# A change to a kernel

A Trainium2 kernel in Tile for eight cores. Each change is traced through the code before it is run; then its result is given, and at the end why.

## The inputs

From the reference program:

~~~python
kernel_name = 'mk_adj_resnorm_d4_adj_r2_e2d566'
~~~

The reference program's inputs, by name, type and shape, before any split over the cores:

~~~text
x: bfloat16 [4096, 128]
adj: bfloat16 [4096, 4096]
L0_gnn_W_in: bfloat16 [128, 128]
L0_gnn_W_out: bfloat16 [128, 128]
L1_gnn_t: bfloat16 [1]
L1_gnn_alpha: bfloat16 [1]
L1_gnn_W: bfloat16 [128, 128]
L1_gnn_b: bfloat16 [128]
L2_gnn_W0: bfloat16 [3, 128, 128]
L2_gnn_b0: bfloat16 [128]
L2_gnn_W1: bfloat16 [3, 128, 128]
L2_gnn_b1: bfloat16 [128]
L3_gnn_beta1: bfloat16 [1]
L3_gnn_beta2: bfloat16 [1]
~~~

## The kernel

This version passes the check below.

~~~python
from concourse import mybir
import concourse.bass as bass
from concourse.masks import make_identity
F32 = mybir.dt.float32
BF = mybir.dt.bfloat16
OP = mybir.AluOpType
ACT = mybir.ActivationFunctionType
AX = mybir.AxisListType
NC = 8
N = 4096
R = N // NC
H = 128
NT = R // 128
EPS = 1e-5
SHIFT = 20.0
BETA_MAX = 18.0
def input_shard_spec():
    return {"adj": (("core_a", "core_b", "hbm"), None)}
def kernel(tc, ins, outs):
    nc = tc.nc
    with tc.sbuf_pool(name="persist", bufs=1) as sb, tc.sbuf_pool(name="work", bufs=4) as wk, \
            tc.psum_pool(name="psum", bufs=1) as ps:
        _body(tc, nc, ins, outs, sb, wk, ps)
def wave(gens):
    for g in gens:
        for _ in g:
            pass
def _body(tc, nc, ins, outs, sb, wk, ps):
    ps2 = tc.psum_pool(name="psum_small", bufs=1)
    psq = ps2.__enter__()
    adj, x = ins["adj"], ins["x"]
    ve, ac, pe, gp = nc.vector, nc.scalar, nc.tensor, nc.gpsimd
    def acc(name, dt=F32, w=512):
        return ps.tile([128, w], dt, name=name, tag="acc", bufs=4)
    def pq_(name, dt=F32, w=512):
        return psq.tile([128, w], dt, name=name, tag="pq", bufs=2)
    def tp_(name, dt=BF, w=512):
        return psq.tile([128, w], dt, name=name, tag="tp", bufs=2)
    A = [sb.tile([128, NT, R], BF, name=f"A{c}") for c in range(NC)]
    AT = sb.tile([128, NT, NC, R], BF, name="AT")
    X0 = sb.tile([128, NC, NT, H], BF, name="X0")
    xo = sb.tile([128, NT, H], BF, name="xo")
    ident = sb.tile([128, 128], BF, name="ident")
    make_identity(nc, ident[:])
    for c in range(NC):
        if c == 1:
            pid = nc.sync.partition_id()
            nc.sync.dma_start(out=xo[:], in_=x[bass.ds(pid * R, R), :].rearrange("(p t) f -> p t f", t=NT))
        nc.sync.dma_start(out=A[c][:],
                          in_=adj[:, c * R:(c + 1) * R].rearrange("(p t) j -> p t j", t=NT))
    nc.sync.dma_start(out=X0[:], in_=x.rearrange("(c p t) f -> p c t f", c=NC, t=NT))
    def wload(name, ap):
        w = sb.tile([128, H], BF, name=name)
        nc.sync.dma_start(out=w[:], in_=ap)
        return w
    Win = wload("Win", ins["L0_gnn_W_in"][:, :])
    Wout = wload("Wout", ins["L0_gnn_W_out"][:, :])
    W1n = wload("W1n", ins["L1_gnn_W"][:, :])
    sc = sb.tile([128, 3], BF, name="sc")
    for i, nm in enumerate(["L1_gnn_alpha", "L3_gnn_beta1", "L3_gnn_beta2"]):
        nc.sync.dma_start(out=sc[:, i:i + 1], in_=ins[nm][:].unsqueeze(0).to_broadcast([128, 1]))
    b1bc = wload("b1bc", ins["L1_gnn_b"][:].unsqueeze(0).to_broadcast([128, H]))
    Wc = [[wload(f"Wc{l}{k}", ins[f"L2_gnn_W{l}"][k, :, :]) for k in range(3)] for l in range(2)]
    cb = []
    for l in range(2):
        t = sb.tile([1, H], BF, name=f"cb{l}")
        nc.sync.dma_start(out=t[:], in_=ins[f"L2_gnn_b{l}"][:].unsqueeze(0))
        cb.append(t)
    onesrow = sb.tile([1, 128], BF, name="onesrow")
    ve.memset(onesrow[:], 1.0)
    mhalf = sb.tile([128, 2], F32, name="mhalf")
    gp.memset(mhalf[:], -0.5)
    def gbuf(name):
        return [sb.tile([128, NC, 258], BF, name=f"{name}{q}") for q in range(NT)]
    ga, gb_, gc = (gbuf(n) for n in ("ga", "gb", "gc"))
    G1, G2, GT, GH, GT2 = ([g[:, :, 0:H] for g in l] for l in (ga, gb_, gc, ga, gb_))
    GA = [[g[:] for g in l] for l in (gc, ga)]
    FO = [g[:, :, 0:2 * H].rearrange("p c (t f) -> p c t f", t=2) for g in gb_[:2]]
    PA = sb.tile([128, NC, R + 8], BF, name="PA")
    RA = sb.tile([128, NC, R + 8], BF, name="RA")
    nsem = 1 + 4 * 8
    with tc.collective(replica_groups=[list(range(NC))],
                       shared_outs=[g[:] for g in ga + gb_ + gc + [RA]], sems=nsem) as cc:
        semi = iter(cc.sems)
        def send(dst, src):
            s = next(semi)
            inc = cc.remote_dma_broadcast_einops(dst, src, remote_sem=s, repeat="R p f -> S p R f")
            cc.wait_inc(s, inc, acquire=[dst])
        rs = sb.tile([128, NT, NC], F32, name="rs")
        with tc.manual_schedule(engines={mybir.EngineType.PE, mybir.EngineType.DVE, mybir.EngineType.Activation}):
            for c in range(NC):
                for t in range(NT):
                    pt = (tp_ if t % 2 else pq_)(f"pt{c}_{t}", BF)
                    for it in range(NT):
                        pe.transpose(pt[:, it * 128:(it + 1) * 128], A[c][:, it, t:R:NT], ident[:])
                    csl = PA[:, c, R + 2 * t:R + 2 * t + 2].bitcast(F32)
                    if t % 2:
                        ac.activation(AT[:, t, c, :], pt[:], ACT.Copy, accum_out=csl)
                    else:
                        ve.tensor_scalar(AT[:, t, c, :], pt[:], 1.0, None, op0=OP.mult, op1=OP.add, accum_out=csl)
                pp = acc(f"pp{c}")
                for it in range(NT):
                    pe.matmul(pp[:], lhsT=xo[:, it, :], rhs=A[c][:, it, :], start=it == 0, stop=it == NT - 1)
                ac.activation(PA[:, c, 0:R], pp[:], ACT.Copy)
                for t in range(NT):
                    junk = wk.tile([128, R], BF, name="junk", bufs=2)
                    ve.tensor_scalar(junk[:], A[c][:, t, :], 1.0, None, op0=OP.mult, op1=OP.add,
                                     accum_out=rs[:, t, c:c + 1])
        s = next(semi)
        inc = cc.remote_dma_broadcast_einops(RA[:], PA[:], remote_sem=s, rearrange="R p S f -> S p R f")
        cc.wait_inc(s, inc, acquire=[RA[:]])
        scf = sb.tile([128, 3], F32, name="scf")
        ve.tensor_copy(out=scf[:], in_=sc[:])
        alpha = scf[:, 0:1]
        om_alpha = sb.tile([128, 1], F32, name="om_alpha")
        ve.tensor_scalar(om_alpha[:], alpha, -1.0, 1.0, op0=OP.mult, op1=OP.add)
        deg = sb.tile([128, NT], F32, name="deg")
        ve.tensor_reduce(deg[:], rs[:], axis=AX.X, op=OP.add)
        def guarded_recip(dst, d, cmp, tag):
            z = wk.tile([128, NT], F32, name=f"z{tag}")
            ve.tensor_scalar(z[:], d, 0.0, None, op0=cmp)
            u = wk.tile([128, NT], F32, name=f"u{tag}")
            if cmp == OP.is_le:
                ve.scalar_tensor_tensor(u[:], d, 0.0, z[:], op0=OP.max, op1=OP.add)
            else:
                ve.tensor_tensor(u[:], d, z[:], op=OP.add)
            ve.reciprocal(dst, u[:])
            return z
        rrow = sb.tile([128, NT], F32, name="rrow")
        guarded_recip(rrow[:], deg[:], OP.is_le, "r")
        inv1 = sb.tile([128, NT], F32, name="inv1")
        od = sb.tile([128, NT], F32, name="od")
        ve.tensor_scalar(od[:], deg[:], alpha, om_alpha[:], op0=OP.mult, op1=OP.add)
        z1 = guarded_recip(inv1[:], od[:], OP.is_equal, "o")
        ve.tensor_scalar(z1[:], z1[:], -1.0, 1.0, op0=OP.mult, op1=OP.add)
        ve.tensor_tensor(inv1[:], inv1[:], z1[:], op=OP.mult)
        cdeg = sb.tile([128, NT], F32, name="cdeg")
        ve.tensor_reduce(cdeg[:], RA[:, :, R:R + 8].bitcast(F32).rearrange("p r t -> p t r"), axis=AX.X, op=OP.add)
        rcol = sb.tile([128, NT], F32, name="rcol")
        guarded_recip(rcol[:], cdeg[:], OP.is_le, "c")
        def ln_stats(v):
            st = wk.tile([128, 6], F32, name="st")
            ve.bn_stats(st[:], v)
            yield
            mv = wk.tile([128, 2], F32, name="mv")
            ve.bn_aggr(mv[:], st[:])
            yield mv
        def layernorm(v, dst):
            mv = yield from _last(ln_stats(v))
            va = wk.tile([128, 1], F32, name="va")
            ve.tensor_scalar(va[:], mv[:, 1:2], EPS, None, op0=OP.add)
            yield
            rstd = wk.tile([128, 1], F32, name="rstd")
            gp.tensor_tensor(rstd[:], va[:], mhalf[:, 0:1], op=OP.pow)
            yield
            ve.tensor_scalar(dst, v, mv[:, 0:1], rstd[:], op0=OP.subtract, op1=OP.mult)
        def _last(g):
            r = None
            for r in g:
                yield
            return r
        def transposed(dst, src, scale=None, bank=None):
            p = tp_("tp", BF, 128)[:, 0:128] if bank is None else bank[:, 256:320].bitcast(BF)
            pe.transpose(p, src, ident[:])
            if scale is None:
                ac.activation(dst, p, ACT.Copy)
            else:
                ac.activation(dst, p, ACT.Copy, scale=scale)
        X1 = sb.tile([128, NT, H], BF, name="X1")
        X1T = sb.tile([128, NT, 128], BF, name="X1T")
        W1T = sb.tile([128, H], BF, name="W1T")
        def l0(it):
            yp = acc(f"yp{it}")
            for k in range(32):
                q, c = divmod(k, NC)
                pe.matmul(yp[:, 0:128], lhsT=X0[:, c, q, :], rhs=AT[:, q, c, it * 128:(it + 1) * 128],
                          start=k == 0, stop=k == 31)
            yT = wk.tile([128, 128], BF, name="yT")
            ac.activation(yT[:], yp[:, 0:128], ACT.Copy)
            yield
            p1 = pq_("p1")
            pe.matmul(p1[:, 0:128], lhsT=yT[:], rhs=Win[:], start=True, stop=True)
            v = wk.tile([128, H], F32, name="v0")
            ve.scalar_tensor_tensor(v[:], p1[:, 0:128], rrow[:, it:it + 1], xo[:, it, :], op0=OP.mult, op1=OP.add)
            yield
            p2 = pq_("p2")
            for r in range(NC):
                pe.matmul(p2[:, 0:128], lhsT=RA[:, r, it:R:NT], rhs=Wout[:], start=r == 0, stop=r == NC - 1)
            v2 = wk.tile([128, H], F32, name="v2")
            ve.scalar_tensor_tensor(v2[:], p2[:, 0:128], rcol[:, it:it + 1], v[:], op0=OP.mult, op1=OP.add)
            yield
            yield from layernorm(v2[:], X1[:, it, :])
            send(G1[it], X1[:, it, :])
            yield
            transposed(X1T[:, it, :], X1[:, it, :], om_alpha[:])
        transposed(W1T[:], W1n[:])
        wave([l0(it) for it in range(NT)])
        def prod(G, tag, feat_major, emit):
            p = [acc(f"{tag}{it}") for it in range(NT)]
            def mm(it, q):
                for c in range(NC):
                    a = AT[:, q, c, it * 128:(it + 1) * 128]
                    g = G[q][:, c, :]
                    pe.matmul(p[it][:, 0:128], lhsT=g if feat_major else a, rhs=a if feat_major else g,
                              start=(q, c) == (0, 0), stop=(q, c) == (NT - 1, NC - 1))
            early = [2, 2, 2, 1]
            for q in range(2):
                for it in range(NT):
                    if q < early[it]:
                        mm(it, q)
            def one(it):
                for q in range(early[it], NT):
                    mm(it, q)
                yield from emit(it, p[it])
            wave([one(it) for it in range(NT)])
        X2 = sb.tile([128, NT, H], BF, name="X2")
        X2T = sb.tile([128, NT, 128], BF, name="X2T")
        def emit1(it, p):
            y = wk.tile([128, 128], BF, name="y1")
            ve.tensor_scalar(y[:], p[:, 0:128], alpha, None, op0=OP.mult)
            yield
            pq = pq_("pq1")
            pe.matmul(pq[:, 0:128], lhsT=X1T[:, it, :], rhs=W1T[:], start=True, stop=False)
            pe.matmul(pq[:, 0:128], lhsT=y[:], rhs=W1T[:], start=False, stop=True)
            v = wk.tile([128, H], F32, name="v0")
            ve.scalar_tensor_tensor(v[:], pq[:, 0:128], inv1[:, it:it + 1], b1bc[:], op0=OP.mult, op1=OP.add)
            yield
            v2 = wk.tile([128, H], F32, name="v2")
            ve.scalar_tensor_tensor(v2[:], v[:], 0.0, X1[:, it, :], op0=OP.max, op1=OP.add)
            yield
            yield from layernorm(v2[:], X2[:, it, :])
            send(G2[it], X2[:, it, :])
            yield
            transposed(X2T[:, it, :], X2[:, it, :])
        prod(G1, "a1_", True, emit1)
        Hh = sb.tile([128, NT, H], BF, name="Hh")
        HhT = sb.tile([128, NT, 128], BF, name="HhT")
        def cheb(l, Gin, Gt, xT, tail, mid=None):
            T1 = sb.tile([128, NT, H], BF, name=f"T1_{l}")
            T1T = sb.tile([128, NT, 128], BF, name=f"T1T_{l}")
            def emit_a(it, p):
                ve.tensor_copy(out=T1[:, it, :], in_=p[:, 0:128])
                send(Gt[it], T1[:, it, :])
                yield
                transposed(T1T[:, it, :], T1[:, it, :])
            prod(Gin, f"ca{l}_", False, emit_a)
            if mid:
                mid()
            def emit_b(it, p):
                pq = pq_("pqc")
                pe.matmul(pq[:, 0:128], lhsT=onesrow[:], rhs=cb[l][:], start=True, stop=False)
                pe.matmul(pq[:, 0:128], lhsT=xT[:, it, :], rhs=Wc[l][0][:], start=False, stop=False)
                pe.matmul(pq[:, 0:128], lhsT=T1T[:, it, :], rhs=Wc[l][1][:], start=False, stop=False)
                t2 = wk.tile([128, 128], BF, name="t2")
                ve.scalar_tensor_tensor(t2[:], p[:, 0:128], 2.0, xT[:, it, :], op0=OP.mult, op1=OP.subtract)
                yield
                pe.matmul(pq[:, 0:128], lhsT=t2[:], rhs=Wc[l][2][:], start=False, stop=True)
                m = wk.tile([128, H], F32, name="em")
                ac.activation(m[:], pq[:, 0:128], ACT.Relu, scale=-1.0)
                e = wk.tile([128, H], F32, name="ee")
                ac.activation(e[:], m[:], ACT.Exp, scale=-1.0)
                yield from tail(it, pq[:, 0:128], e, p)
            prod(Gt, f"cb{l}_", True, emit_b)
        def tail_h(it, pq, e, p):
            r = wk.tile([128, H], F32, name="er")
            ve.tensor_scalar(r[:], pq, 0.0, -1.0, op0=OP.max, op1=OP.add)
            yield
            ve.tensor_tensor(Hh[:, it, :], e[:], r[:], op=OP.add)
            send(GH[it], Hh[:, it, :])
            yield
            transposed(HhT[:, it, :], Hh[:, it, :])
        XN = [sb.tile([128, NT, 258], BF, name=f"XN{l}") for l in range(2)]
        XB = [sb.tile([128, NT, 128], BF, name=f"XB{l}") for l in range(2)]
        shift = sb.tile([128, 1], F32, name="shift")
        gp.memset(shift[:], -SHIFT)
        for l in range(2):
            gp.memset(XN[l][:, :, 256:258], 1.0)
        def attn_send(l, it, xn, bank):
            transposed(XN[l][:, it, 0:128], xn, bank=bank)
            send(GA[l][it], XN[l][:, it, :])
            ve.tensor_scalar(XB[l][:, it, :], XN[l][:, it, 0:128], scf[:, 1 + l:2 + l], None, op0=OP.mult)
        def tail_x3(it, pq, e, p):
            r = wk.tile([128, H], F32, name="er")
            ve.scalar_tensor_tensor(r[:], pq, 0.0, X2[:, it, :], op0=OP.max, op1=OP.add)
            yield
            v = wk.tile([128, H], F32, name="v2")
            ve.tensor_tensor(v[:], r[:], e[:], op=OP.add)
            yield
            mv = yield from _last(ln_stats(v[:]))
            ab = wk.tile([128, 2], F32, name="ab")
            ve.tensor_scalar(ab[:, 0:1], mv[:, 1:2], EPS, None, op0=OP.add)
            hv = wk.tile([128, 1], F32, name="hv")
            ve.tensor_scalar(hv[:], mv[:, 1:2], float(H), None, op0=OP.mult)
            yield
            ve.scalar_tensor_tensor(ab[:, 1:2], ab[:, 0:1], 1e-24, hv[:], op0=OP.mult, op1=OP.max)
            rs2 = wk.tile([128, 2], F32, name="rs2")
            gp.tensor_tensor(rs2[:], ab[:], mhalf[:], op=OP.pow)
            yield
            xn = wk.tile([128, H], BF, name="xn")
            ve.tensor_scalar(xn[:], v[:], mv[:, 0:1], rs2[:, 1:2], op0=OP.subtract, op1=OP.mult)
            ve.tensor_scalar(XN[0][:, it, 128:256], v[:], mv[:, 0:1], rs2[:, 0:1], op0=OP.subtract, op1=OP.mult)
            yield
            attn_send(0, it, xn[:], p)
        def masks():
            for g in range(NC):
                q, c = g // 2, 4 * (g % 2)
                ve.tensor_scalar(A[g][:], AT[:, q, c:c + 4, :], 0.0, 1e-30, op0=OP.is_gt, op1=OP.max)
        cheb(0, G2, GT, X2T, tail_h, masks)
        cheb(1, GH, GT2, HhT, tail_x3)
        X4 = sb.tile([128, NT, H], BF, name="X4")
        ps2.__exit__(None, None, None)
        ps3 = tc.psum_pool(name="psum_scores", bufs=1, reuse_waits="tile")
        pss = ps3.__enter__()
        def attn(l, tail, lag=2):
            for h in range(2):
                po = [acc(f"po{l}_{2 * h + u}") for u in range(2)]
                Ps = {}
                def score(g):
                    q, c = g // 2, 4 * (g % 2)
                    s_ = pss.tile([128, 4, 256], F32, name="s", tag="s", bufs=2)
                    for k in range(4):
                        pe.matmul(s_[:, k, :], lhsT=GA[l][q][:, c + k, 0:128], rhs=XB[l][:, 2 * h:2 * h + 2, :],
                                  start=True, stop=True)
                    e = wk.tile([128, 4, 256], BF, name="e", bufs=3)
                    ac.activation(e[:], s_[:], ACT.Exp, bias=shift[:])
                    P = wk.tile([128, 4, 256], BF, name="P", bufs=4)
                    ve.tensor_tensor(P[:], e[:], A[g][:, :, 256 * h:256 * (h + 1)], op=OP.min)
                    Ps[g] = P
                def pv(g, u):
                    q, c = g // 2, 4 * (g % 2)
                    for k in range(4):
                        pe.matmul(po[u][:, 0:129], lhsT=Ps[g][:, k, 128 * u:128 * (u + 1)],
                                  rhs=GA[l][q][:, c + k, 128:257], start=g == 0 and k == 0, stop=g == 7 and k == 3)
                for g in range(8):
                    score(g)
                    if g >= lag:
                        pv(g - lag, 0)
                        pv(g - lag, 1)
                def one(u):
                    for g in range(8 - lag, 8):
                        pv(g, u)
                    rz = wk.tile([128, 1], F32, name="rz")
                    ve.reciprocal(rz[:], po[u][:, 128:129])
                    yield
                    yield from tail(2 * h + u, po[u], rz[:])
                wave([one(u) for u in range(2)])
        def tail_a(it, p, rz):
            dst = XN[1][:, it, 128:256]
            y = wk.tile([128, H], F32, name="ya")
            ac.activation(y[:], p[:, 0:128], ACT.Copy, scale=rz)
            yield
            ve.scalar_tensor_tensor(dst, y[:], 0.3, y[:], op0=OP.mult, op1=OP.max)
            yield
            sq = wk.tile([128, H], F32, name="sq")
            ss = wk.tile([128, 1], F32, name="ss")
            ac.activation(sq[:], dst, ACT.Square, accum_out=ss[:])
            yield
            ve.tensor_scalar(ss[:], ss[:], 1e-24, None, op0=OP.max)
            rn = wk.tile([128, 1], F32, name="rn")
            gp.tensor_tensor(rn[:], ss[:], mhalf[:, 0:1], op=OP.pow)
            yield
            xn = wk.tile([128, H], BF, name="xn")
            ve.tensor_scalar(xn[:], dst, rn[:], None, op0=OP.mult)
            yield
            attn_send(1, it, xn[:], p)
        def tail_b(it, p, rz):
            h = wk.tile([128, H], F32, name="v0")
            y = wk.tile([128, H], F32, name="ya")
            ac.activation(y[:], p[:, 0:128], ACT.Copy, scale=rz)
            yield
            ve.scalar_tensor_tensor(h[:], y[:], 0.3, y[:], op0=OP.mult, op1=OP.max)
            yield
            v2 = wk.tile([128, H], F32, name="v2")
            ve.tensor_tensor(v2[:], h[:], XN[0][:, it, 128:256], op=OP.add)
            yield
            yield from layernorm(v2[:], X4[:, it, :])
            h, u = divmod(it, 2)
            send(FO[h][:, :, u, :], X4[:, it, :])
            if u == 1:
                nc.sync.dma_start(
                    out=outs[0].rearrange("(c p t) f -> p c t f", c=NC, t=NT)[:, :, 2 * h:2 * h + 2, :], in_=FO[h])
        attn(0, tail_a)
        attn(1, tail_b)
    ps3.__exit__(None, None, None)
~~~

## The check

Each version is built for the chip and then run in the instruction-level simulator with its race detector on. The run must end, and the outputs must be finite and agree with the reference within bounds. A version can fail by a data race, a semaphore race, a deadlock, NaN or inf, wrong values, a read of memory that it has not written, or a refusal by the build. The simulator fills memory that was never written with NaN and refuses most reads of bytes that still belong to an earlier tile. Tile gives a tile its slot at its first write; tiles of one tag take their slots in the order in which the code first writes them, while other ready work may be reordered; a deadlock over slots is found when the kernel is built.

## Change 1, to the kernel above

~~~diff
--- before.py
+++ after.py
@@ -147,11 +147,8 @@
             yield mv
         def layernorm(v, dst):
             mv = yield from _last(ln_stats(v))
-            va = wk.tile([128, 1], F32, name="va")
-            ve.tensor_scalar(va[:], mv[:, 1:2], EPS, None, op0=OP.add)
-            yield
             rstd = wk.tile([128, 1], F32, name="rstd")
-            gp.tensor_tensor(rstd[:], va[:], mhalf[:, 0:1], op=OP.pow)
+            gp.tensor_scalar(rstd[:], mv[:, 1:2], EPS, -0.5, op0=OP.add, op1=OP.pow)
             yield
             ve.tensor_scalar(dst, v, mv[:, 0:1], rstd[:], op0=OP.subtract, op1=OP.mult)
         def _last(g):
~~~

### Trace

1. The diff has one hunk, inside `layernorm`. It removes the tile `va` (tag "va", pool `wk`, [128,1] F32), its `ve.tensor_scalar` add of `EPS`, and one `yield`. It replaces `gp.tensor_tensor(rstd[:], va[:], mhalf[:, 0:1], op=OP.pow)` by `gp.tensor_scalar(rstd[:], mv[:, 1:2], EPS, -0.5, op0=OP.add, op1=OP.pow)`. Tags "mv" and "rstd" remain; no PSUM bank, collective semaphore or loop bound changes.

2. Is any use of `va` left? Printed uses were the allocation, the add and the pow, all in the hunk. `tail_x3` has its own `ab`, and `tail_a` uses `ss`. No dangling name remains. The work pool loses one tag of four small slots, so space can only shrink.

3. Who writes `mv[:, 1:2]` before the new read? `ln_stats` runs `ve.bn_stats(st[:], v)`, then `ve.bn_aggr(mv[:], st[:])`, then `yield mv`. `_last` loops `for r in g: yield` and returns the last r. First item: r = None from the bare `yield`; second item: r = mv; then `return r`. So `mv` in `layernorm` is the tile, and `bn_aggr` fills both columns, mean and variance. Bytes 4 to 7 of each partition's row are written before the Pool instruction is issued.

4. Is the Vector write to Pool read ordered? Formerly the Pool read `va`, written by Vector; now it reads `mv`, also written by Vector. Both are pool tiles, and the dependency is tracked from tile accesses, so a wait on `bn_aggr` goes on the Pool instruction. The call sites of `layernorm` are `l0`, `emit1` and `tail_b`. The `manual_schedule` block closes after the `junk` loop, before all three, so none of them lies in it.

5. Can a later `mv` overwrite a slot the Pool still reads? Pool `wk` has bufs=4, so the fifth `mv`, the first of `emit1`, takes the slot of `l0(0)`. The accessors of the old tile are `bn_aggr`, the new Pool read and the final `ve.tensor_scalar(dst, v, mv[:, 0:1], rstd[:], ...)`. The release depends on all accessors, and the final Vector op itself needs `rstd`, hence the Pool result. A middle trip, `l0(2)`, holds slot 2; the last, `tail_b` with it=3, frees by the same chain.

6. Could slots now deadlock? The order per call is st, mv, rstd where it was st, mv, va, rstd. `rstd` of one call is released after that call's final Vector op, which waits on nothing from a later call. Four slots against sequential `wave` iteration give no cycle. The dropped `yield` does not interleave anything, since `wave` runs each generator to its end with `for _ in g: pass`.

7. Is the instruction legal on Pool? Input and output are SBUF, F32, [128,1] on both sides, starting at byte offsets 4 and 0 of their tiles, both multiples of 4. No PSUM operand appears, so the Trainium skill's GPSIMD page, which bars that engine from PSUM, is not offended. The scalars `EPS` and -0.5 are fp32 immediates. The ALU op pow already runs on this engine in `tensor_tensor`; two-op `tensor_scalar` with immediates is used on Vector as `-1.0, 1.0, op0=OP.mult, op1=OP.add`. That the Pool form accepts `pow` as second op the Trainium skill does not say; this stays a residual risk, with no printed line against it.

8. Does Pool read stale partitions of another core? Each Q7 core works on its own 16 partitions elementwise, input and output on partitions 0 to 127 alike, and the producer is Vector. The GPSIMD page's warning about consecutive Pool instructions concerns partitions written by another core in the preceding Pool instruction; here there is no Pool producer.

9. Are the values equal? Before: (var + 1e-5) written to F32, then raised to `mhalf` = -0.5. Now: op0 adds 1e-5, op1 raises to -0.5, in that operand order. With var = 1.0 both give about 0.999995; with var = 0 both give about 316.2, finite. A reversed pow, (-0.5)^x, would need a reverse flag, and none is set. `mhalf` stays used in `tail_x3` and `tail_a`.

10. Weighing: the riskiest new access is the Pool read of `mv[:, 1:2]`, closed by `ve.bn_aggr(mv[:], st[:])` and tracked tile dependencies. The only open doubt is a refusal of `pow` in the Pool `tensor_scalar`. The forecast is that the version passes.

Verdict before the run: it passes the check (chance of passing: 85 in 100).

### Result

The version was refused by the build.

~~~text
AssertionError: tensor_scalar on nc.gpsimd: op0=add and op1=pow must each be one of bypass, add, subtract, mult, max, min, is_equal, is_gt, is_ge, is_le, is_lt, the Pool engine's TENSOR_SCALAR op set (neuron-cc: NCC_IXCG966 "Instruction engine check failed (Pool)"; a bit-vector op pair is a Vector-engine-only form there, NCC_IBIR766). not_equal and the bit-vector ops run on nc.vector.tensor_scalar; divide, pow, mod and abs_max on neither engine's tensor_scalar
~~~

## Trying a fix

The build refuses `gp.tensor_scalar(rstd[:], mv[:, 1:2], EPS, -0.5, op0=OP.add, op1=OP.pow)`, the line the change added in `layernorm`. The message's Pool set contains op0=add but not op1=pow, and it says that pow is in neither engine's `tensor_scalar`, so moving the line to `ve` would not help. Steps 7 and 10 named this doubt and set it aside. A repair can supply pow through `gp.tensor_tensor` with `mhalf`, as `tail_x3` and `tail_a` do, and keep `va` and its Vector add out. A Pool `tensor_scalar` with only the add can write `rstd`, which the pow then updates in place. No other printed `tensor_scalar` uses pow.

~~~diff
--- before.py
+++ after.py
@@ -149,5 +149,6 @@
             mv = yield from _last(ln_stats(v))
             rstd = wk.tile([128, 1], F32, name="rstd")
-            gp.tensor_scalar(rstd[:], mv[:, 1:2], EPS, -0.5, op0=OP.add, op1=OP.pow)
+            gp.tensor_scalar(rstd[:], mv[:, 1:2], EPS, None, op0=OP.add)
+            gp.tensor_tensor(rstd[:], rstd[:], mhalf[:, 0:1], op=OP.pow)
             yield
             ve.tensor_scalar(dst, v, mv[:, 0:1], rstd[:], op0=OP.subtract, op1=OP.mult)
~~~

The add is in the quoted Pool set, and the pow returns to the form that passed before. Both instructions cover partitions 0 to 127, so each Pool core reads only what it wrote itself, and the tile dependency orders them. The sum is still rounded to F32 before the pow. No tile or semaphore is added. The small remaining risk is a rule on the in-place Pool operand or on the None scalar. Chance of passing: 93 in 100.

The patched version passed the check.

The run confirms that the build takes both Pool forms and that the values stay within bounds; the patched version was not run on a chip. The patch cures the fault for the check. It gives up the single fused instruction, while `va`, its Vector add and its `yield` stay out. The forecast's "reads only what it wrote itself" is false for the add: `ve.bn_aggr` on Vector writes `mv[:, 1:2]`.

## Why change 1 failed

The rule is a build check, stated in the message: both ops of a `tensor_scalar` on `nc.gpsimd` have to belong to the set allowed for that instruction on that engine. One op outside it is enough for the build to refuse the instruction. Before the change, `layernorm` had its add in a Vector `tensor_scalar` and took the power in `gp.tensor_tensor` with `mhalf`, a form outside this rule.

On a chip. The build refuses this version, so no program exists and nothing reaches a chip.

The trace in hindsight. Step 7 reached the deciding line and passed over it: "this stays a residual risk, with no printed line against it". Just before that it had leaned on pow running in `tensor_tensor` and on Vector's two-op form with `-1.0, 1.0`. Neither is evidence: the first is another instruction, the second another engine with `mult` and `add`.

The printed code gave a hint, though no proof. Every `OP.pow` in the passing kernel, in `layernorm`, `tail_x3` and `tail_a`, is a `gp.tensor_tensor` against a tile filled by `gp.memset(mhalf[:], -0.5)`. A constant tile kept only to carry an exponent suggests that the immediate form was not available. The patched version returns to that tile for the power. Step 10 named the right doubt but still ranked the read of `mv[:, 1:2]` as the riskiest point.

To carry over. When an edit folds two ops into one `tensor_scalar`, check each op against the set that this instruction allows on its engine; `pow` working in `gp.tensor_tensor` does not make it legal in `tensor_scalar` on either engine.
